# A change to a kernel

A Trainium2 kernel in raw Bass. Each change is traced through the code before it is run; then its result is given, and at the end why.

## The inputs

From the reference program:

~~~python
kernel_name = 'mk_seq_postln_d1_jaxref_r4_5f8911'
~~~

The reference program's inputs, by name, type and shape:

~~~text
L0_attn_x: float32 [4, 1024, 256]
L0_attn_Wq: float32 [256, 256]
L0_attn_bq: float32 [256]
L0_attn_Wdown: float32 [256, 64]
L0_attn_bdown: float32 [64]
L0_attn_Wup: float32 [64, 512]
L0_attn_bup: float32 [512]
L0_attn_Wout: float32 [256, 256]
L0_attn_bout: float32 [256]
L0_ffn_Wg: float32 [8, 256]
L0_ffn_W1: float32 [8, 1024, 256]
L0_ffn_b1: float32 [8, 1024]
L0_ffn_Wo: float32 [256, 512]
L0_ffn_bo: float32 [256]
~~~

## The kernel

This version passes the check below. Parts that the changes do not touch are left out, as marked.

~~~python
from contextlib import ExitStack
import numpy as np
import concourse.bass as bass
from concourse import mybir
F32 = mybir.dt.float32
BF16 = mybir.dt.bfloat16
U32 = mybir.dt.uint32
I32 = mybir.dt.int32
ALU = mybir.AluOpType
ACT = mybir.ActivationFunctionType
AX = mybir.AxisListType
P = 128
N, D = 4096, 256
NC = D // P
H, DH = 16, 16
HG = H * H
LAT = 64
E, HID = 8, 512
TOPK = 2
T = N // P
GT = 4
NG = T // GT
U = 2 * GT
BR = 256
CAP = N + BR
NB = N * TOPK // BR + E - 1
ZROW = E * CAP
# ... lines 28 to 45 stand in the diff
        "iota8": np.ascontiguousarray(np.broadcast_to(np.arange(E, dtype=np.float32), (P, E))),
        "base8": np.ascontiguousarray(np.broadcast_to(np.arange(E, dtype=np.float32) * CAP, (P, E))),
        "iotab": np.ascontiguousarray(np.broadcast_to(np.arange(NB, dtype=np.float32), (P, NB))),
    }
def bc(ap, shape):
    return ap.broadcast_to(shape)
def postln_kernel(nc, d, out):
    with ExitStack() as ctx:
        def sb(name, shape, dt=F32):
            return ctx.enter_context(nc.sbuf_tensor(name, shape, dt))
        def psum(name, shape):
            return ctx.enter_context(nc.psum_tensor(name, shape, F32))
        def sem(name):
            return ctx.enter_context(nc.semaphore(name))
        routed_x = nc.dram_tensor("routed_x", (ROWS, D), F32, kind="Internal").ap()
        x1_dram = nc.dram_tensor("x1_dram", (T, P, D), F32, kind="Internal").ap()
        routed_y = nc.dram_tensor("routed_y", (NB * BR, D), F32, kind="Internal").ap()
        eye = sb("eye", [P, P])
        before = sb("before", [P, P])
        ones = sb("ones_sb", [P, P])
        before_b = sb("before_b", [P, P], BF16)
# ... lines 67 to 73 stand in the diff
        wup = sb("wup", [LAT + 1, 2 * D])
        bq = sb("bq", [1, D])
        wout = sb("wout", [P, NC, D])
# ... lines 77 to 87 left out
        def sb1(name, shape, dt=F32):
            return stage1.enter_context(nc.sbuf_tensor(name, shape, dt))
        w1_raw = sb1("w1_raw", [P, NC * 2 * HID])
        xt = sb1("xt", [P, GT, NC, P])
# ... lines 92 to 106 stand in the diff
        osum = sb1("osum", [P, D])
        onorm = sb1("onorm", [P, 2, D])
# ... lines 109 to 134 left out
        posi = sb1("posi", [P, 2, GT, TOPK], U32)
# ... lines 136 to 151 left out
        CH = HID // P
        b1 = sb("b1", [P, E, 2, CH])
# ... lines 154 to 178 left out
        of_expert = vprod_all[:, 1024:1024 + T * TOPK * E].rearrange("p (k e) -> p k e", e=E)
        res3 = vprod_all[:, 0:2048].rearrange("p (b t n) -> p b t n", b=2, t=GT)
        o3 = vprod_all[:, 2048:4096].rearrange("p (b t n) -> p b t n", b=2, t=GT)
        ps_qk = psum("ps_qk", [P, 512])
        ps_v = psum("ps_v", [P, 512])
        ps_s = psum("ps_s", [P, 512])
# ... lines 185 to 208 stand in the diff
        y_ready, ln_step = sem("y_ready"), sem("ln_step")
        rstd_ready, x1_ready = sem("rstd_ready"), sem("x1_ready")
        v_copied, lat_ones, count_consts, consts_in = sem("v_copied"), sem("lat_ones"), sem("count_consts"), sem("consts_in")
        x1t_ready, x1t_copied, x1_stored = sem("x1t_ready"), sem("x1t_copied"), sem("x1_stored")
        logits_ready, gexp_ready, route_step = sem("logits_ready"), sem("gexp_ready"), sem("route_step")
        count_ready = sem("count_ready")
# ... lines 215 to 221 stand in the diff
        table_step, zeros_set, tails_zeroed = sem("table_step"), sem("zeros_set"), sem("tails_zeroed")
        wo_hi_done, wo_lo_done = sem("wo_hi_done"), sem("wo_lo_done")
# ... lines 224 to 230 left out
        gathered = [[sem(f"gathered{k}{n}") for n in range(GT)] for k in range(2)]
        xr_in = [[sem(f"xr_in{k}{n}") for n in range(GT)] for k in range(2)]
# ... lines 233 to 239 stand in the diff
        LATE_LOADS = 4
        TABLE = 24
        GATED = 3 * CH
        hidden_bank = [ps_qk, ps_v, ps_s, ps_t]
        block = ctx.enter_context(nc.Block())
        def after_waits(eng):
            eng.sem_inc(waits_met, 1)
        def slots(eng, slot):
            for j in range(U):
                slot(0, j, False)
            with eng.Fori(1, T // U) as m:
                for j in range(U):
                    slot(m, j, True)
            for j in range(U):
                slot(T // U, j, False)
        def tile_of(m, j, lag, steady):
            lag += 2
            t = m * U + (j - lag)
            return t, (j - lag) % U, steady or 0 <= t < T, (lambda k: steady or t >= k)
        def weight_chunks(m, j, steady):
            if j % GT == GT - 1:
                g, first = m * 2 + j // GT, 0
            elif j % GT == 0:
                g, first = m * 2 + j // GT - 1, 2
# ... lines 264 to 278 stand in the diff
                    slot(m, j, False)
            with eng.Fori(2, NB // 3) as m:
                for j in range(3):
                    slot(m, j, True)
# ... lines 283 to 287 left out
        def group_slots(eng, slot):
# ... lines 289 to 294 left out
            slot(NG // 2, 0, False)
        def late_group(m, j, lag, steady):
            g = m * 2 + (j - lag)
            return g, (j - lag) % 2, steady or 0 <= g < NG, (lambda k: steady or g >= k)
        @block.sync
# ... lines 300 to 306 stand in the diff
                sp.dma_start(buf[:], d[name]).then_inc(consts_in, 16)
                if name == "eye":
                    for t in range(2, GT):
                        sp.dma_start(xt[:, t], d["xT"][t]).then_inc(xt_in[t], 16)
            def slot(m, j, steady):
                t, jt, live, past = tile_of(m, j, 0, steady)
                if live:
                    if past(GT):
                        sp.wait_ge(ln_step, LN * (t - GT) + 1)
                    sp.dma_start(xtok[:, jt % GT], d["x"][t]).then_inc(x_in[jt % GT], 16)
                t, jt, live, past = tile_of(m, j, -2, steady)
                if live and past(GT):
                    sp.wait_ge(qkv_ready, t - GT + 1)
                    sp.dma_start(xt[:, jt % GT], d["xT"][t]).then_inc(xt_in[jt % GT], 16)
                t, jt, live, past = tile_of(m, j, 4, steady)
                if live:
                    sp.wait_ge(x1_ready, t + 1)
                    sp.dma_start(x1_dram[t], x1[:, jt]).then_inc(x1_stored, 16)
                    sp.wait_ge(x1_stored, 16 * (t + 1))
                    after_waits(sp)
                if j % GT == 1 and (steady or m * 2 + j // GT < E):
                    g = m * 2 + j // GT
                    if steady or g > 0:
                        sp.wait_ge(w1_lo_done, W1C * g)
                    sp.dma_start(w1_raw[:], d["w1"][g]).then_inc(w1_in, 16)
                if not steady and m == 0 and j == GT:
                    for name, buf in (("b1", b1), ("wo", wo_raw), ("bo", bo), ("iotab", iotab)):
                        sp.dma_start(buf[:], d[name]).then_inc(w2_in, 16)
            slots(sp, slot)
            sp.wait_ge(zeros_set, 1)
            sp.dma_start(routed_x[ZROW:ZROW + BR].rearrange("(r p) d -> p r d", p=P), zeros[:]).then_inc(tails_zeroed, 16)
            sp.wait_ge(table_step, 1)
            for e in range(E):
                end = sp.value_load(tab_end[0:1, e:e + 1], min_val=e * CAP, max_val=e * CAP + N)
# ... lines 341 to 347 stand in the diff
                if live:
                    if past(3):
                        sp.wait_ge(x_lo_done, b - 2)
                    src = sp.value_load(tab_row[0:1, bass.ds(b, 1)], min_val=0, max_val=ROWS - BR)
                    sp.dma_start(xrow[:, jb], routed_x[bass.ds(src, BR)].rearrange("(r p) d -> p r d", p=P)
                                 ).then_inc(xrow_in[jb], 16)
                b, jb, live, past = block_of(m, j, 3, steady)
                if live:
                    sp.wait_ge(yrow_biased, b + 1)
# ... lines 357 to 359 left out
            def group_slot(m, j, steady):
                g, k, live, past = late_group(m, j, 0, steady)
                if live:
                    for n in range(GT):
                        if past(2):
                            sp.wait_ge(mixed_first, GT * (g - 2) + n + 1)
                        sp.dma_start(xr[:, k, n], x1_dram[g * GT + n]).then_inc(xr_in[k][n], 16)
            group_slots(sp, group_slot)
            for k in range(2):
                sp.wait_ge(stored[k], 16 * NG // 2)
        @block.tensor
        def _(pe):
            def latent(m, j, t, jt, past):
                pe.wait_ge(xt_in[jt % GT], 16 * rounds(m, j, -2))
                if past(1):
                    pe.wait_ge(lat_copied, t)
                if past(2):
                    pe.wait_ge(v_copied, t - 1)
# ... lines 378 to 387 stand in the diff
                pe.matmul(ps_qk[:, D:2 * D], lat[:, jt % 2], wup[:, 0:D], start=True, stop=True)
                pe.matmul(ps_v[:, 0:D], lat[:, jt % 2], wup[:, D:2 * D], start=True, stop=True).then_inc(qkv_ready, 1)
            pe.wait_ge(w_in, 16 * WEIGHT_LOADS)
            pe.wait_ge(wq_in, 16)
# ... lines 392 to 401 left out
            def slot(m, j, steady):
# ... lines 403 to 407 left out
                t, jt, live, past = tile_of(m, j, 1, steady)
                if live:
                    b = jt % 2
# ... lines 411 to 417 stand in the diff
                t, jt, live, past = tile_of(m, j, 3, steady)
                if live:
                    pe.wait_ge(norm_step, NORM * (t + 1))
# ... lines 421 to 428 left out
                if live:
# ... lines 430 to 432 left out
                    if not steady:
                        pe.wait_ge(ot_copied, min(t + 2, T))
# ... lines 435 to 441 left out
                if live:
                    pe.wait_ge(ot_copied, t + 1)
                    if past(1):
                        pe.wait_ge(ln_step, LN * (t - 1) + 1)
                    for c in range(NC):
                        pe.matmul(ps_y[:, 0:D], ot[:, c], wout[:, c], start=(c == 0), stop=False)
                    mm = pe.matmul(ps_y[:, 0:D], ones[0:1, :], bout[:], start=False, stop=True)
# ... lines 449 to 455 stand in the diff
                    for k in range(GT):
                        for kk in range(k):
                            pe.matmul(ps_pos[:, k], ones_b[:], member[:, kk], start=(kk == 0), stop=False)
                        pe.matmul(ps_pos[:, k], before_b[:], member[:, k], start=(k == 0), stop=True)
                    for k in range(GT):
                        mm = pe.matmul(ps_tot, ones_b[:], member[:, k], start=(k == 0), stop=(k == GT - 1))
                    mm.then_inc(count_ready, 1)
                for g, c in weight_chunks(m, j, steady)[1:]:
                    weights_left(g, c)
                t, jt, live, past = tile_of(m, j, 5, steady)
# ... lines 466 to 472 stand in the diff
            slots(pe, slot)
            pe.wait_ge(w1_lo_done, W1C * E)
# ... lines 475 to 478 left out
            pe.wait_ge(gexp_ready, NG)
# ... lines 480 to 525 left out
        def _(act):
            act.dma_start(xt[:, 0], d["xT"][0]).then_inc(xt_in[0], 16)
            act.dma_start(wq[:], d["wq"]).then_inc(wq_in, 16)
            act.wait_ge(w_in, 16 * WEIGHT_LOADS)
            def copy_latent(t, jt, past):
                act.wait_ge(lat_ready, t + 1)
                if past(2):
                    act.wait_ge(qkv_ready, t - 1)
                act.activation(lat[0:LAT, jt % 2], ps_lat, ACT.Identity, bias=bdown[:]).then_inc(lat_copied, 1)
            def copy_weights_left(g, c):
                act.wait_ge(w1_left, g * W1C + c + 1)
                act.copy(w1_lo[:, bass.ds(g, 1), c * 512:(c + 1) * 512].rearrange("p o n -> p (o n)"), ps_o[:]).then_inc(w1_lo_done, 1)
            def slot(m, j, steady):
                if not steady and m == 0 and j == 3:
                    act.wait_ge(consts_in, 16 * CONST_LOADS)
                    act.activation(eye_neg[:], eye[:], ACT.Copy, scale=-1.0).then_inc(eye_neg_set, 1)
                t, jt, live, past = tile_of(m, j, 4, steady)
                if live:
# ... lines 544 to 549 stand in the diff
                    act.activation(mean_shift[:], neg_mean[:], ACT.Copy, scale=inverse).then_inc(shift_step, 1)
                    act.wait_ge(shift_step, 2 * t + 2)
                    act.activation(x1[:, jt], res[:, jt % 2], ACT.Identity, bias=mean_shift[:],
                                   scale=inverse).then_inc(x1_ready, 1)
                for g, c in weight_chunks(m, j, steady)[:1]:
                    copy_weights_left(g, c)
                q, k, live, past = group_of(m, j, steady)
# ... lines 557 to 568 stand in the diff
                    if past(2):
                        act.wait_ge(x1t_ready, t - 1)
                    if past(1):
                        act.wait_ge(y_ready, t)
                    act.copy(ot[:].rearrange("p c k -> p (c k)"), ps_t[:, 0:D]).then_inc(ot_copied, 1)
                t, jt, live, past = tile_of(m, j, 5, steady)
                if live:
# ... lines 576 to 578 left out
                    act.copy(x1t[:].rearrange("p c k -> p (c k)"), ps_t[:, D:2 * D]).then_inc(x1t_copied, 1)
                if j % GT == 2 and (steady or m * 2 + j // GT < NG):
                    g = m * 2 + j // GT
                    act.wait_ge(w1_in, 16 * (g + 1))
                    act.copy(w1_hi[:, g], w1_raw[:]).then_inc(w1_hi_done, 1)
                t, jt, live, past = tile_of(m, j, -2, steady)
                if live:
                    if past(1):
                        act.wait_ge(qkv_ready, t)
                    copy_latent(t, jt, past)
# ... lines 589 to 594 stand in the diff
                    act.copy(v[:, jt % GT], ps_v[:, 0:D]).then_inc(v_copied, 1)
                for g, c in weight_chunks(m, j, steady)[1:]:
                    copy_weights_left(g, c)
                t, jt, live, past = tile_of(m, j, 1, steady)
# ... lines 599 to 607 stand in the diff
            act.copy(eye_b[:], eye[:]).then_inc(eye_b_set, 1)
            act.wait_ge(table_step, TABLE)
            def block_slot(m, j, steady):
                b, jb, live, past = block_of(m, j, 1, steady)
                if live:
# ... lines 613 to 615 left out
                    act.copy(xsplit[:, jb, 0], xrow[:, jb].rearrange("p r n -> p (r n)")).then_inc(x_hi_done, 1)
                b, jb, live, past = block_of(m, j, 2, steady)
                if live:
                    e = act.value_load(tab_expert[0:1, bass.ds(b, 1)], min_val=0, max_val=E - 1)
                    for c in range(CH):
# ... lines 621 to 623 left out
                        act.activation(sig[:, c], hidden_bank[c][:, BR:2 * BR], ACT.Sigmoid,
                                       bias=b1[:, bass.ds(e, 1), 1, c:c + 1].rearrange("p o n -> p (o n)")).then_inc(sig_ready, 1)
                b, jb, live, past = block_of(m, j, 1, steady)
                if live:
# ... lines 628 to 630 left out
                    act.copy(xts[:, jb].rearrange("p s c n -> p (s c n)"), ps_xt).then_inc(xt_copied, 1)
                b, jb, live, past = block_of(m, j, 3, steady)
                if live:
# ... lines 634 to 636 left out
                    act.copy(yrow[:, jb].rearrange("p r n -> p (r n)"), ps_y[:]).then_inc(yrow_copied, 1)
# ... lines 638 to 643 left out
            act.wait_ge(table_step, TABLE)
            group_slots(act, group_slot)
# ... lines 646 to 707 stand in the diff
                    pool.wait_ge(ln_step, LN * (t + 1))
# ... lines 709 to 717 stand in the diff
            pool.wait_ge(w2_in, 16 * LATE_LOADS)
            pool.wait_ge(table_step, TABLE)
            def block_slot(m, j, steady):
                b, jb, live, past = block_of(m, j, 1, steady)
                if live:
# ... lines 723 to 725 left out
                    pool.tensor_tensor(xsplit[:, jb, 1], xrow[:, jb].rearrange("p r n -> p (r n)"),
                                       xsplit[:, jb, 0], ALU.subtract).then_inc(x_lo_done, 1)
                b, jb, live, past = block_of(m, j, 3, steady)
                if live:
                    pool.wait_ge(yrow_copied, b + 1)
                    pool.tensor_tensor(yrow[:, jb], yrow[:, jb],
                                       bo[:].rearrange("p (o n) -> p o n", o=1).broadcast_to([P, BR // P, D]),
                                       ALU.add).then_inc(yrow_biased, 1)
# ... lines 734 to 736 left out
            def group_slot(m, j, steady):
                g, k, live, past = late_group(m, j, 0, steady)
                if live:
# ... lines 740 to 742 left out
                    pool.tensor_copy(pick[:, k], pos[:, bass.ds(g * GT, GT)]).then_inc(picked, 1)
                    pool.wait_ge(picked, g + 1)
                    for n in range(GT):
                        if past(2):
                            pool.wait_ge(mixed, GT * (g - 2) + n + 1)
                        after_waits(pool)
                        for s in range(TOPK):
                            pool.indirect_dma_start(
                                yg[:, k, n, s], None, routed_y,
                                bass.IndirectOffsetOnAxis(ap=pick[:, k, n, s:s + 1], axis=0)).then_inc(gathered[k][n], 16)
# ... lines 753 to 757 left out
                    pool.tensor_tensor(rstd3[:, k], veps3[:], mhalf3[:], ALU.pow).then_inc(rstd3_ready, 1)
            group_slots(pool, group_slot)
# ... lines 760 to 766 stand in the diff
                t, jt, live, past = tile_of(m, j, 0, steady)
                t1, jt1, live1, past1 = tile_of(m, j, 1, steady)
                t2, jt2, live2, past2 = tile_of(m, j, 2, steady)
                t3, jt3, live3, past3 = tile_of(m, j, 3, steady)
# ... lines 771 to 814 stand in the diff
                if live2:
                    dve.wait_ge(norm_step, NORM * t2 + 1)
                    dve.reciprocal(zinv[:], zsum[:]).then_inc(norm_step, 1)
# ... lines 818 to 842 stand in the diff
                    for n in range(GT):
                        dve.max(top[:, n], score[:, n]).then_inc(route_step, 1)
                if live3:
                    dve.wait_ge(y_ready, t3 + 1)
                    dve.wait_ge(x_in[jt3 % GT], 16 * rounds(m, j, 3))
                    if past3(2):
                        dve.wait_ge(x1_ready, t3 - 1)
                    if past3(1):
                        dve.wait_ge(ln_step, LN * t3)
                    dve.tensor_tensor(res[:, b3], ps_y[:, 0:D], xtok[:, jt3 % GT], ALU.add).then_inc(ln_step, 1)
                if routed:
                    dve.wait_ge(route_step, at + 9)
                    after_waits(dve)
# ... lines 856 to 865 stand in the diff
                    dve.tensor_copy(topf[:], topi[:, :, 0:TOPK]).then_inc(route_step, 1)
                    dve.scalar_tensor_tensor(out=vsum[:], in0=top[:, :, 0], scalar=GATE_EPS, in1=top[:, :, 1],
                                             op0=ALU.add, op1=ALU.add).then_inc(route_step, 1)
# ... lines 869 to 874 stand in the diff
                        dve.tensor_tensor(onehot[:, :, s], iota8[:].rearrange("p (o e) -> p o e", o=1).broadcast_to([P, GT, E]),
                                          topf[:, :, s:s + 1].broadcast_to([P, GT, E]), ALU.is_equal).then_inc(route_step, 1)
                    dve.wait_ge(route_step, at + 15)
                    dve.reciprocal(vinv[:], vsum[:]).then_inc(route_step, 1)
                    dve.wait_ge(route_step, at + 17)
                    dve.tensor_tensor(member[:], onehot[:, :, 0], onehot[:, :, 1], ALU.add).then_inc(route_step, 1)
                    dve.wait_ge(route_step, at + 18)
                    dve.tensor_tensor(comb[:, bass.ds(q * GT, GT)], top[:, :, 0:TOPK],
                                      vinv[:].rearrange("p (t o) -> p t o", o=1).broadcast_to([P, GT, TOPK]),
                                      ALU.mult).then_inc(route_step, 1)
                if routed:
                    dve.wait_ge(count_ready, q + 1)
                    run_b = run[:].rearrange("p (o e) -> p o e", o=1).broadcast_to([P, GT, E])
                    dve.tensor_tensor(pos8[:], ps_pos, run_b, ALU.add).then_inc(route_step, 1)
                if routed:
                    dve.wait_ge(route_step, at + 21)
                    for s in range(TOPK):
                        ins = dve.tensor_tensor(pos_sel[:, :, s], onehot[:, :, s], pos8[:], ALU.mult)
                    ins.then_inc(route_step, 1)
                    dve.tensor_tensor(run[:], run[:], ps_tot, ALU.add).then_inc(route_step, 1)
                    dve.wait_ge(route_step, at + 22)
                    dve.tensor_reduce(posf[:], pos_sel[:], AX.X, ALU.add).then_inc(route_step, 1)
                    dve.wait_ge(route_step, at + 24)
                    dve.tensor_copy(posi[:, k], posf[:]).then_inc(route_step, 1)
                    dve.tensor_copy(pos_x[:, bass.ds(q * GT, GT)], posf[:])
                    dve.tensor_copy(choice[:, bass.ds(q * GT, GT)], topf[:]).then_inc(pos_kept, 1)
                if live2:
                    dve.wait_ge(vprod_pool, t2 + 1)
                    dve.wait_ge(vprod_dve, t2 + 1)
                    dve.tensor_reduce(osum[:], vprod[:], AX.X, ALU.add).then_inc(norm_step, 1)
# ... lines 905 to 985 left out
            def group_slot(m, j, steady):
                g, k, live, past = late_group(m, j, 0, steady)
                if live:
                    for step in range(GT + 3):
                        n = step
                        if n < GT:
# ... lines 992 to 995 left out
                            dve.scalar_tensor_tensor(out=res3[:, k, n], in0=yg[:, k, n, 0], scalar=comb[:, bass.ds(g * GT + n, 1), 0],
                                                     in1=xr[:, k, n], op0=ALU.mult, op1=ALU.add).then_inc(mixed_first, 1)
                        n = step - 1
                        if 0 <= n < GT:
                            dve.wait_ge(mixed_first, GT * g + n + 1)
                            dve.scalar_tensor_tensor(out=res3[:, k, n], in0=yg[:, k, n, 1], scalar=comb[:, bass.ds(g * GT + n, 1), 1],
                                                     in1=res3[:, k, n], op0=ALU.mult, op1=ALU.add).then_inc(mixed, 1)
# ... lines 1003 to 1009 left out
                        if 0 <= n < GT:
                            dve.wait_ge(stats_ready, GT * g + n + 1)
                            after_waits(dve)
# ... lines 1013 to 1016 left out
                    dve.tensor_scalar(veps3[:], mv3[:, k, :, 1], LN_EPS, None, ALU.add).then_inc(veps3_ready, 1)
                g, k, live, past = late_group(m, j, 1, steady)
                if live:
                    dve.wait_ge(rstd3_ready, g + 1)
                    if past(2):
                        dve.wait_ge(stored[k], 16 * (m + (j - 1) // 2))
                    for n in range(GT):
                        ins = dve.tensor_scalar(o3[:, k, n], res3[:, k, n], mv3[:, k, n, 0:1], rstd3[:, k, n:n + 1],
# ... lines 1025 to 1036 stand in the diff
        return a.reshape(NC, P, -1).transpose(1, 0, 2)
# ... lines 1038 to 1048 stand in the diff
        "w1": g["ffn_W1"].transpose(0, 2, 1).reshape(E, NC, P, 2 * HID).transpose(0, 2, 1, 3).reshape(E, P, NC * 2 * HID),
        "b1": g["ffn_b1"].reshape(E, 2, HID // P, P).transpose(3, 0, 1, 2),
        "wo": g["ffn_Wo"].T.reshape(HID // P, P, D).transpose(1, 0, 2),
# ... lines 1052 to 1067 left out
~~~

## The check

Each version is built for the chip and then run in the instruction-level simulator with its race detector on. The run must end, and the outputs must be finite and agree with the reference within bounds. A version can fail by a data race, a semaphore race, a deadlock, NaN or inf, wrong values, a read of memory that it has not written, or a refusal by the build. The simulator fills memory that was never written with NaN and refuses most reads of bytes that still belong to an earlier tile.

## Change 1, to the kernel above

~~~diff
--- before.py
+++ after.py
@@ -28,18 +28,10 @@
 ROWS = ZROW + BR
 LN_EPS, GATE_EPS = 1e-5, 1e-9
 QUARTER = DH ** -0.5
-DIMS = (8, 7, 6, 6)
-HEADS = (12, 10, 10, 9)
-FILL_DIMS = 11
-DRAIN_HEADS = 12
+DIMS = 9
+HEADS = 8
 def shape_constants():
-    inv = (np.float32(1.0) / np.power(np.float32(10000.0), np.arange(0, DH, 2, dtype=np.float32) / np.float32(DH))).astype(np.float32)
-    ang = np.arange(1024, dtype=np.float32)[:, None] * inv[None, :]
-    cos, sin = np.cos(ang).astype(np.float32), np.sin(ang).astype(np.float32)
-    rope = np.stack([np.concatenate([cos, cos], 1), np.concatenate([-sin, sin], 1)], 1)
-    rope = rope.reshape(U, P, 2 * DH).transpose(1, 0, 2)
     return {
-        "rope": np.ascontiguousarray(rope),
         "eye": np.eye(P, dtype=np.float32),
         "before": np.triu(np.ones((P, P), np.float32), 1),
         "ones": np.ones((P, P), np.float32),
@@ -67,7 +59,6 @@
         ones_b = sb("ones_b", [P, P], BF16)
         iota8 = sb("iota8", [P, E])
         base8 = sb("base8", [P, E])
-        rope = sb("rope", [P, U, 2 * DH])
         wq = sb("wq", [P, NC, D])
         wdown = sb("wdown", [P, NC, LAT])
         bdown = sb("bdown", [LAT, 1])
@@ -92,15 +83,13 @@
         xtok = sb1("xtok", [P, GT, D])
         x1 = sb1("x1", [P, U, D])
         lat = sb1("lat", [LAT + 1, 2, P])
-        qk_cos = sb1("qk_cos", [P, 2 * D])
-        qk_sin = sb1("qk_sin", [P, 2 * D])
-        qkr = sb1("qkr", [P, 2, 2 * D])
+        qk = sb1("qk", [P, 2, 2 * D])
         v = sb1("v", [P, GT, D])
         sprod = sb1("sprod", [P, 2, DH, HG])
         smax = sb1("smax", [P, H])
         sdiff = sb1("sdiff", [P, 2, HG])
         eye_neg = sb1("eye_neg", [P, P], BF16)
-        probs = sb1("probs", [P, 2, HG])
+        probs = sb1("probs", [P, 2, HG - HEADS * H])
         zsum = sb1("zsum", [P, H])
         zinv = sb1("zinv", [P, H])
         vprod = sb1("vprod", [P, HG, H])
@@ -185,24 +174,23 @@
         ps_t = psum("ps_t", [P, 512])
         ps_o = psum("ps_o", [P, 512])
         ps_y = psum("ps_y", [P, 512])
-        ps_g = psum("ps_g", [P, 512])
+        ps_p = psum("ps_p", [P, 512])
         ps_r = psum("ps_r", [P, 512])
         ps_lat = ps_v[0:LAT, D:D + P]
         ps_xt = ps_o[:].bitcast(BF16)
-        logits = ps_g[:, 0:GT * E].rearrange("p (t e) -> p t e", e=E)
-        ps_pos = ps_r[:, 0:GT * E].rearrange("p (t e) -> p t e", e=E)
-        ps_tot = ps_r[:, GT * E:(GT + 1) * E]
-        w_in, wq_in, rope_in, before_in = sem("w_in"), sem("wq_in"), sem("rope_in"), sem("before_in")
+        logits = ps_r[:, 0:GT * E].rearrange("p (t e) -> p t e", e=E)
+        ps_pos = ps_r[:, GT * E:2 * GT * E].rearrange("p (t e) -> p t e", e=E)
+        ps_tot = ps_r[:, 2 * GT * E:(2 * GT + 1) * E]
+        w_in, wq_in, before_in, ones_in = sem("w_in"), sem("wq_in"), sem("before_in"), sem("ones_in")
         x_in = [sem(f"x_in{k}") for k in range(GT)]
         xt_in = [sem(f"xt_in{k}") for k in range(GT)]
         w1_in = sem("w1_in")
         lat_ready, lat_copied = sem("lat_ready"), sem("lat_copied")
-        qkv_ready, qk_taken = sem("qkv_ready"), sem("qk_taken")
-        rope_step = sem("rope_step")
+        qkv_ready, qk_copied = sem("qkv_ready"), sem("qk_copied")
         sprod_dve, sprod_pool = sem("sprod_dve"), sem("sprod_pool")
-        scores_ready, scores_copied = sem("scores_ready"), sem("scores_copied")
+        scores_ready = sem("scores_ready")
         max_ready, diff_ready = sem("max_ready"), sem("diff_ready")
-        exp_ready = sem("exp_ready")
+        exp_ready, exp_pool = sem("exp_ready"), sem("exp_pool")
         vprod_dve, vprod_pool = sem("vprod_dve"), sem("vprod_pool")
         norm_step = sem("norm_step")
         ot_ready, ot_copied = sem("ot_ready"), sem("ot_copied")
@@ -215,7 +203,8 @@
         w1_hi_done, w1_left, w1_lo_done = sem("w1_hi_done"), sem("w1_left"), sem("w1_lo_done")
         eye_neg_set, shift_step = sem("eye_neg_set"), sem("shift_step")
         const_set = sem("const_set")
-        scattered, pos_kept = sem("scattered"), sem("pos_kept")
+        scattered = [sem(f"scattered{n}") for n in range(GT)]
+        pos_kept = sem("pos_kept")
         stored = [sem(f"stored{k}") for k in range(2)]
         waits_met = sem("waits_met")
         w2_in = sem("w2_in")
@@ -233,7 +222,7 @@
         mixed_first, mixed = sem("mixed_first"), sem("mixed")
         stats_ready, mv_ready = sem("stats_ready"), sem("mv_ready")
         veps3_ready, rstd3_ready, out_ready = sem("veps3_ready"), sem("rstd3_ready"), sem("out_ready")
-        ROPE, NORM, LN, ROUTE = 3, 4, 4, 25
+        NORM, LN, ROUTE = 4, 4, 25
         WEIGHT_LOADS = 4
         W1C = NC * 2 * HID // 512
         CONST_LOADS = 7
@@ -264,15 +253,14 @@
             else:
                 return []
             return [(g, first), (g, first + 1)] if steady or 0 <= g < E else []
-        def dve_dims(m, j, steady):
-            return FILL_DIMS if not steady and m == 0 and j < GT else DIMS[j % GT]
-        def dve_heads(m, j, steady):
-            return DRAIN_HEADS if not steady and m == T // U else HEADS[j % GT]
         def rounds(m, j, lag):
             return m * 2 + (j - lag - 2) // GT + 1
         def group_of(m, j, steady):
             q = m * 2 + (j - 11) // GT
             return q, ((j - 11) // GT) % 2, j % GT == 3 and (steady or 0 <= q < NG), (lambda k: steady or q >= k)
+        def scatter_of(m, j, steady):
+            q, n = m * 2 + (j - 11) // GT, (j - 11) % GT
+            return q, n, ((j - 11) // GT) % 2, steady or 0 <= q < NG
         def block_slots(eng, slot):
             for m in range(2):
                 for j in range(3):
@@ -300,7 +288,6 @@
         def _(sp):
             for name, buf in (("wdown", wdown), ("bdown", bdown), ("wup", wup), ("bq", bq)):
                 sp.dma_start(buf[:], d[name]).then_inc(w_in, 16)
-            sp.dma_start(rope[:], d["rope"]).then_inc(rope_in, 16)
             sp.dma_start(xt[:, 1], d["xT"][1]).then_inc(xt_in[1], 16)
             for name, buf in (("eye", eye), ("wout", wout), ("bout", bout), ("wg", wg), ("iota8", iota8),
                               ("base8", base8), ("base8", run)):
@@ -341,7 +328,8 @@
                 sp.dma_start(routed_x[bass.ds(end, BR)].rearrange("(r p) d -> p r d", p=P),
                              zeros[:]).then_inc(tails_zeroed, 16)
             sp.wait_ge(tails_zeroed, 16 * (E + 1))
-            sp.wait_ge(scattered, 16 + 16 * T * TOPK)
+            for n in range(GT):
+                sp.wait_ge(scattered[n], 16 * TOPK * NG)
             sp.wait_ge(table_step, TABLE)
             def block_slot(m, j, steady):
                 b, jb, live, past = block_of(m, j, 0, steady)
@@ -378,10 +366,11 @@
                 for c in range(NC):
                     mm = pe.matmul(ps_lat, wdown[:, c], xt[:, jt % GT, c], start=(c == 0), stop=(c == NC - 1))
                 mm.then_inc(lat_ready, 1)
-            def qkv(t, jt, past):
-                pe.wait_ge(lat_copied, t + 1)
+            def qkv(t, jt, past, more):
+                pe.wait_ge(lat_copied, t + 2 if more else t + 1)
                 if past(1):
-                    pe.wait_ge(qk_taken, t)
+                    pe.wait_ge(qk_copied, t)
+                    pe.wait_ge(sprod_dve, t)
                 for c in range(NC):
                     pe.matmul(ps_qk[:, 0:D], xt[:, jt % GT, c], wq[:, c], start=(c == 0), stop=False)
                 pe.matmul(ps_qk[:, 0:D], ones[0:1, :], bq[:], start=False, stop=True)
@@ -411,7 +400,7 @@
                     pe.wait_ge(sprod_dve, t + 1)
                     pe.wait_ge(sprod_pool, t + 1)
                     if past(1):
-                        pe.wait_ge(scores_copied, t)
+                        pe.wait_ge(diff_ready, t)
                     for k in range(DH):
                         mm = pe.matmul(ps_s[:, 0:HG], eye[:], sprod[:, b, k], start=(k == 0), stop=(k == DH - 1))
                     mm.then_inc(scores_ready, 1)
@@ -449,7 +438,7 @@
                     mm.then_inc(y_ready, 1)
                 t, jt, live, past = tile_of(m, j, -1, steady)
                 if live:
-                    qkv(t, jt, past)
+                    qkv(t, jt, past, steady or t + 1 < T)
                 q, k, live, past = group_of(m, j, steady)
                 if live:
                     pe.wait_ge(route_step, ROUTE * q + 19)
@@ -466,7 +455,7 @@
                 if live:
                     pe.wait_ge(x1t_copied, t + 1)
                     if jt % GT == 0 and past(GT):
-                        pe.wait_ge(route_step, ROUTE * (rounds(m, j, 5) - 2) + 2)
+                        pe.wait_ge(route_step, ROUTE * (rounds(m, j, 5) - 2) + 23)
                     for c in range(NC):
                         mm = pe.matmul(logits[:, jt % GT], x1t[:, c], wg[:, c], start=(c == 0), stop=(c == NC - 1))
                     mm.then_inc(logits_ready, 1)
@@ -544,6 +533,9 @@
                     act.wait_ge(rstd_ready, t + 1)
                     if past(1):
                         act.wait_ge(x1_ready, t)
+                    if past(U):
+                        act.wait_ge(scattered[jt % GT], 16 * TOPK * (rounds(m, j, 4) - 2))
+                        act.wait_ge(x1_stored, 16 * (t - U + 1))
                     inverse = rstd[:, jt % 2:jt % 2 + 1]
                     act.activation(neg_mean[:], mv[:, jt % 2, 0:1], ACT.Copy, scale=-1.0).then_inc(shift_step, 1)
                     act.wait_ge(shift_step, 2 * t + 1)
@@ -557,12 +549,6 @@
                 if live:
                     act.wait_ge(route_step, ROUTE * q + 2)
                     act.activation(gexp[:], gdiff[:], ACT.Exp).then_inc(gexp_ready, 1)
-                t, jt, live, past = tile_of(m, j, 1, steady)
-                if live:
-                    act.wait_ge(scores_ready, t + 1)
-                    if past(2):
-                        act.wait_ge(exp_ready, t - 1)
-                    act.copy(sdiff[:, jt % 2], ps_s[:, 0:HG]).then_inc(scores_copied, 1)
                 t, jt, live, past = tile_of(m, j, 3, steady)
                 if live:
                     act.wait_ge(ot_ready, t + 1)
@@ -589,6 +575,10 @@
                 t, jt, live, past = tile_of(m, j, -1, steady)
                 if live:
                     act.wait_ge(qkv_ready, t + 1)
+                    if past(2):
+                        act.wait_ge(sprod_dve, t - 1)
+                        act.wait_ge(sprod_pool, t - 1)
+                    act.copy(qk[:, jt % 2, DIMS * H:], ps_qk[:, DIMS * H:]).then_inc(qk_copied, 1)
                     if past(GT):
                         act.wait_ge(vprod_dve, t - GT + 1)
                         act.wait_ge(vprod_pool, t - GT + 1)
@@ -599,9 +589,12 @@
                 if live:
                     act.wait_ge(diff_ready, t + 1)
                     if past(2):
-                        act.wait_ge(norm_step, NORM * (t - 1))
                         act.wait_ge(vprod_pool, t - 1)
-                    act.activation(probs[:, jt % 2], sdiff[:, jt % 2], ACT.Exp, scale=QUARTER).then_inc(exp_ready, 1)
+                    act.activation(probs[:, jt % 2], sdiff[:, jt % 2, HEADS * H:], ACT.Exp, scale=QUARTER).then_inc(exp_pool, 1)
+                    if past(1):
+                        act.wait_ge(norm_step, NORM * (t - 1) + 1)
+                        act.wait_ge(vprod_dve, t)
+                    act.activation(ps_p[:, 0:HG], sdiff[:, jt % 2], ACT.Exp, scale=QUARTER).then_inc(exp_ready, 1)
             slots(act, slot)
             act.wait_ge(w2_in, 16 * LATE_LOADS)
             act.copy(wo_hi[:], wo_raw[:]).then_inc(wo_hi_done, 1)
@@ -646,62 +639,40 @@
         @block.gpsimd
         def _(pool):
             pool.dma_start(before[:], d["before"]).then_inc(before_in, 16)
-            pool.dma_start(ones[:], d["ones"]).then_inc(scattered, 16)
+            pool.dma_start(ones[:], d["ones"]).then_inc(ones_in, 16)
             pool.memset(mhalf[:], -0.5).then_inc(const_set, 1)
             pool.wait_ge(const_set, 1)
             pool.memset(lat[LAT:LAT + 1], 1.0).then_inc(lat_ones, 1)
             pool.wait_ge(lat_ones, 1)
             pool.wait_ge(before_in, 16)
-            pool.wait_ge(scattered, 16)
+            pool.wait_ge(ones_in, 16)
             pool.tensor_copy(before_b[:], before[:]).then_inc(count_consts, 1)
             pool.tensor_copy(ones_b[:], ones[:]).then_inc(count_consts, 1)
-            copies = [(n, s) for n in range(GT) for s in range(TOPK)]
-            EARLY = 5
-            def scatter(k, n, s):
-                pool.indirect_dma_start(routed_x, bass.IndirectOffsetOnAxis(ap=posi[:, k, n, s:s + 1], axis=0),
-                                        x1[:, k * GT + n], None).then_inc(scattered, 16)
             def slot(m, j, steady):
-                if j % GT == 1 and (steady or 0 <= m * 2 + (j - 13) // GT < NG):
-                    pool.wait_ge(scattered, 16 + 16 * GT * TOPK * (m * 2 + (j - 13) // GT + 1))
                 t, jt, live, past = tile_of(m, j, 2, steady)
                 if live:
                     b = jt % 2
-                    pool.wait_ge(exp_ready, t + 1)
+                    pool.wait_ge(exp_pool, t + 1)
                     pool.wait_ge(v_copied, t + 1)
                     if past(1):
                         pool.wait_ge(norm_step, NORM * (t - 1) + 3)
-                    first = dve_heads(m, j, steady)
-                    n = H - first
+                    n = H - HEADS
                     pool.tensor_tensor(
-                        vprod[:, first * DH:].rearrange("p (h d) g -> p h d g", h=n),
-                        probs[:, b, first * H:].rearrange("p (h o g) -> p h o g", h=n, o=1).broadcast_to([P, n, DH, H]),
-                        v[:, jt % GT].rearrange("p (o g d) -> p o d g", o=1, g=H).broadcast_to([P, n, DH, H]),
+                        vprod[:, HEADS * DH:].rearrange("p (h d) g -> p h d g", h=n),
+                        probs[:, b].rearrange("p (h o g) -> p h o g", h=n, o=1).broadcast_to([P, n, DH, H]),
+                        v[:, jt % GT].rearrange("p (o d g) -> p o d g", o=1, g=H).broadcast_to([P, n, DH, H]),
                         ALU.mult).then_inc(vprod_pool, 1)
                 t, jt, live, past = tile_of(m, j, 0, steady)
                 if live:
                     b = jt % 2
-                    pool.wait_ge(rope_step, ROPE * (t + 1))
+                    pool.wait_ge(qk_copied, t + 1)
                     if past(2):
                         pool.wait_ge(scores_ready, t - 1)
-                    first = dve_dims(m, j, steady)
-                    n = DH - first
-                    qr = qkr[:, b, 0:D].rearrange("p (h o d) -> p d h o", h=H, o=1)[:, first:].broadcast_to([P, n, H, H])
-                    kr = qkr[:, b, D:2 * D].rearrange("p (o g d) -> p d o g", o=1, g=H)[:, first:].broadcast_to([P, n, H, H])
-                    pool.tensor_tensor(sprod[:, b, first:].rearrange("p d (h g) -> p d h g", h=H), qr, kr,
+                    n = DH - DIMS
+                    qr = qk[:, b, DIMS * H:D].rearrange("p (d h o) -> p d h o", h=H, o=1).broadcast_to([P, n, H, H])
+                    kr = qk[:, b, D + DIMS * H:].rearrange("p (d o g) -> p d o g", o=1, g=H).broadcast_to([P, n, H, H])
+                    pool.tensor_tensor(sprod[:, b, DIMS:].rearrange("p d (h g) -> p d h g", h=H), qr, kr,
                                        ALU.mult).then_inc(sprod_pool, 1)
-                t, jt, live, past = tile_of(m, j, 1, steady)
-                if live:
-                    pool.wait_ge(max_ready, t + 1)
-                    diff = sdiff[:, jt % 2].rearrange("p (h g) -> p h g", h=H)
-                    pool.tensor_tensor(diff, diff,
-                                       smax[:].rearrange("p (h o) -> p h o", o=1).broadcast_to([P, H, H]),
-                                       ALU.subtract).then_inc(diff_ready, 1)
-                q, k, routed, past = group_of(m, j, steady)
-                if routed:
-                    pool.wait_ge(route_step, ROUTE * (q + 1))
-                    after_waits(pool)
-                    for n, s in copies[:EARLY]:
-                        scatter(k, n, s)
                 t, jt, live, past = tile_of(m, j, 3, steady)
                 if live:
                     b = jt % 2
@@ -709,9 +680,14 @@
                     if past(2):
                         pool.wait_ge(x1_ready, t - 1)
                     pool.tensor_tensor(rstd[:, b:b + 1], veps[:, b:b + 1], mhalf[:], ALU.pow).then_inc(rstd_ready, 1)
+                q, n, k, routed = scatter_of(m, j, steady)
                 if routed:
-                    for n, s in copies[EARLY:]:
-                        scatter(k, n, s)
+                    if n == 0:
+                        pool.wait_ge(route_step, ROUTE * (q + 1))
+                        after_waits(pool)
+                    for s in range(TOPK):
+                        pool.indirect_dma_start(routed_x, bass.IndirectOffsetOnAxis(ap=posi[:, k, n, s:s + 1], axis=0),
+                                                x1[:, k * GT + n], None).then_inc(scattered[n], 16)
             slots(pool, slot)
             pool.memset(mhalf3[:], -0.5).then_inc(const_set, 1)
             pool.wait_ge(const_set, 2)
@@ -760,7 +736,6 @@
         @block.vector
         def _(dve):
             dve.memset(zeros[:], 0.0).then_inc(zeros_set, 1)
-            dve.wait_ge(rope_in, 16)
             def slot(m, j, steady):
                 if not steady and m == 0 and j == 4:
                     dve.wait_ge(consts_in, 16 * CONST_LOADS)
@@ -771,44 +746,34 @@
                 b, b1, b2, b3 = jt % 2, jt1 % 2, jt2 % 2, jt3 % 2
                 q, k, routed, _ = group_of(m, j, steady)
                 at = ROUTE * q
-                dims, heads = dve_dims(m, j, steady), dve_heads(m, j, steady)
                 if routed:
                     dve.wait_ge(logits_ready, GT * (q + 1))
                     dve.tensor_reduce(gmax[:], logits[:], AX.X, ALU.max).then_inc(route_step, 1)
                 if live:
-                    dve.wait_ge(qkv_ready, t + 1)
-                    if past(1):
-                        dve.wait_ge(rope_step, ROPE * t)
-                    qk = ps_qk[:].rearrange("p (h d) -> p h d", h=2 * H)
-                    dve.tensor_tensor(
-                        qk_cos[:].rearrange("p (h d) -> p h d", h=2 * H), qk,
-                        rope[:, jt, 0:DH].rearrange("p (o d) -> p o d", o=1).broadcast_to([P, 2 * H, DH]),
-                        ALU.mult).then_inc(rope_step, 1)
+                    dve.wait_ge(qk_copied, t + 1)
+                    if past(2):
+                        dve.wait_ge(scores_ready, t - 1)
+                    qr = ps_qk[:, 0:DIMS * H].rearrange("p (d h o) -> p d h o", h=H, o=1).broadcast_to([P, DIMS, H, H])
+                    kr = qk[:, b, D:D + DIMS * H].rearrange("p (d o g) -> p d o g", o=1, g=H).broadcast_to([P, DIMS, H, H])
+                    dve.tensor_tensor(sprod[:, b, 0:DIMS].rearrange("p d (h g) -> p d h g", h=H), qr, kr,
+                                      ALU.mult).then_inc(sprod_dve, 1)
                 if routed:
                     dve.wait_ge(route_step, at + 1)
                     dve.tensor_tensor(gdiff[:], logits[:], gmax[:].rearrange("p (t o) -> p t o", o=1).broadcast_to([P, GT, E]),
                                       ALU.subtract).then_inc(route_step, 1)
-                if live:
-                    for half in range(2):
-                        a, z = half * DH // 2, (1 - half) * DH // 2
-                        ins = dve.tensor_tensor(
-                            qk_sin[:].rearrange("p (h d) -> p h d", h=2 * H)[:, :, a:a + DH // 2],
-                            qk[:, :, z:z + DH // 2],
-                            rope[:, jt, DH + a:DH + a + DH // 2].rearrange("p (o d) -> p o d", o=1)
-                            .broadcast_to([P, 2 * H, DH // 2]), ALU.mult)
-                        ins.then_inc(rope_step, 1) if half == 0 else ins.then_inc(qk_taken, 1)
                 if live2:
                     dve.wait_ge(exp_ready, t2 + 1)
                     if past2(1):
                         dve.wait_ge(norm_step, NORM * t2)
-                    dve.tensor_reduce(zsum[:], probs[:, b2].rearrange("p (h g) -> p h g", h=H), AX.X,
+                    dve.tensor_reduce(zsum[:], ps_p[:, 0:HG].rearrange("p (h g) -> p h g", h=H), AX.X,
                                       ALU.add).then_inc(norm_step, 1)
-                if live:
-                    dve.wait_ge(qk_taken, t + 1)
-                    if past(2):
-                        dve.wait_ge(sprod_pool, t - 1)
-                        dve.wait_ge(sprod_dve, t - 1)
-                    dve.tensor_tensor(qkr[:, b], qk_cos[:], qk_sin[:], ALU.add).then_inc(rope_step, 1)
+                if live2:
+                    dve.wait_ge(v_copied, t2 + 1)
+                    dve.tensor_tensor(
+                        vprod[:, 0:HEADS * DH].rearrange("p (h d) g -> p h d g", h=HEADS),
+                        ps_p[:, 0:HEADS * H].rearrange("p (h o g) -> p h o g", h=HEADS, o=1).broadcast_to([P, HEADS, DH, H]),
+                        v[:, jt2 % GT].rearrange("p (o d g) -> p o d g", o=1, g=H).broadcast_to([P, HEADS, DH, H]),
+                        ALU.mult).then_inc(vprod_dve, 1)
                 if routed:
                     dve.wait_ge(gexp_ready, q + 1)
                     dve.tensor_reduce(gz[:], gexp[:], AX.X, ALU.add).then_inc(route_step, 1)
@@ -818,25 +783,9 @@
                 if routed:
                     dve.wait_ge(route_step, at + 3)
                     dve.reciprocal(gzinv[:], gz[:]).then_inc(route_step, 1)
-                if live:
-                    dve.wait_ge(rope_step, ROPE * (t + 1))
-                    if past(2):
-                        dve.wait_ge(scores_ready, t - 1)
-                    qr = qkr[:, b, 0:D].rearrange("p (h o d) -> p d h o", h=H, o=1)[:, 0:dims].broadcast_to([P, dims, H, H])
-                    kr = qkr[:, b, D:2 * D].rearrange("p (o g d) -> p d o g", o=1, g=H)[:, 0:dims].broadcast_to([P, dims, H, H])
-                    dve.tensor_tensor(sprod[:, b, 0:dims].rearrange("p d (h g) -> p d h g", h=H), qr, kr,
-                                      ALU.mult).then_inc(sprod_dve, 1)
-                if routed:
                     dve.wait_ge(route_step, at + 4)
                     dve.tensor_tensor(score[:], gexp[:], gzinv[:].rearrange("p (t o) -> p t o", o=1).broadcast_to([P, GT, E]),
                                       ALU.mult).then_inc(route_step, 1)
-                if live2:
-                    dve.wait_ge(v_copied, t2 + 1)
-                    dve.tensor_tensor(
-                        vprod[:, 0:heads * DH].rearrange("p (h d) g -> p h d g", h=heads),
-                        probs[:, b2, 0:heads * H].rearrange("p (h o g) -> p h o g", h=heads, o=1).broadcast_to([P, heads, DH, H]),
-                        v[:, jt2 % GT].rearrange("p (o g d) -> p o d g", o=1, g=H).broadcast_to([P, heads, DH, H]),
-                        ALU.mult).then_inc(vprod_dve, 1)
                 if routed:
                     dve.wait_ge(route_step, at + 5)
                     after_waits(dve)
@@ -856,10 +805,10 @@
                     for n in range(GT):
                         dve.max_index(topi[:, n], top[:, n], score[:, n]).then_inc(route_step, 1)
                 if live1:
-                    dve.wait_ge(scores_copied, t1 + 1)
+                    dve.wait_ge(scores_ready, t1 + 1)
                     if past1(1):
                         dve.wait_ge(diff_ready, t1)
-                    dve.tensor_reduce(smax[:], sdiff[:, b1].rearrange("p (h g) -> p h g", h=H), AX.X,
+                    dve.tensor_reduce(smax[:], ps_s[:, 0:HG].rearrange("p (h g) -> p h g", h=H), AX.X,
                                       ALU.max).then_inc(max_ready, 1)
                 if routed:
                     dve.wait_ge(route_step, at + 13)
@@ -869,6 +818,14 @@
                 if live3:
                     dve.wait_ge(ln_step, LN * t3 + 1)
                     dve.bn_stats(stats[:], res[:, b3]).then_inc(ln_step, 1)
+                if live1:
+                    dve.wait_ge(max_ready, t1 + 1)
+                    if past1(2):
+                        dve.wait_ge(exp_ready, t1 - 1)
+                    dve.tensor_tensor(sdiff[:, b1].rearrange("p (h g) -> p h g", h=H),
+                                      ps_s[:, 0:HG].rearrange("p (h g) -> p h g", h=H),
+                                      smax[:].rearrange("p (h o) -> p h o", o=1).broadcast_to([P, H, H]),
+                                      ALU.subtract).then_inc(diff_ready, 1)
                 if routed:
                     dve.wait_ge(route_step, at + 14)
                     for s in range(TOPK):
@@ -1025,12 +982,13 @@
                                                 ALU.subtract, ALU.mult)
                     ins.then_inc(out_ready, 1)
             group_slots(dve, group_slot)
-_CONSTANTS = ("rope", "eye", "before", "ones", "iota8", "base8")
 def arrange(inputs):
     g = {k.split("_", 1)[1]: np.asarray(v) for k, v in inputs.items()}
     x = g["attn_x"].reshape(T, P, D)
-    wup = g["attn_Wup"].reshape(LAT, H, 2, DH).transpose(0, 2, 1, 3).reshape(LAT, 2 * D)
-    bup = g["attn_bup"].reshape(H, 2, DH).transpose(1, 0, 2).reshape(2 * D)
+    wup = g["attn_Wup"].reshape(LAT, H, 2, DH).transpose(0, 2, 3, 1).reshape(LAT, 2 * D)
+    bup = g["attn_bup"].reshape(H, 2, DH).transpose(1, 2, 0).reshape(2 * D)
+    wq = g["attn_Wq"].reshape(D, H, DH).transpose(0, 2, 1).reshape(D, D)
+    bq = g["attn_bq"].reshape(H, DH).T.reshape(1, D)
     def rows(a, n):
         return np.broadcast_to(a, (P, n))
     def chunks(a):
@@ -1038,11 +996,11 @@
     d = {
         "x": x,
         "xT": x.reshape(T, P, NC, P).transpose(0, 3, 2, 1),
-        "wq": chunks(g["attn_Wq"]),
+        "wq": chunks(wq),
         "wdown": chunks(g["attn_Wdown"]),
         "bdown": g["attn_bdown"].reshape(LAT, 1),
         "wup": np.concatenate([wup, bup.reshape(1, 2 * D)], 0),
-        "bq": g["attn_bq"].reshape(1, D),
+        "bq": bq,
         "wout": chunks(g["attn_Wout"]),
         "bout": g["attn_bout"].reshape(1, D),
         "wg": chunks(g["ffn_Wg"].T),
~~~

### Trace

1. Hunks in the diff's order.
- Constants: `DIMS = 9`, `HEADS = 8` become scalars; the rope table goes.
- SBUF: `rope`, `qk_cos`, `qk_sin`, `qkr` go; `qk` [P, 2, 512] arrives; `probs` shrinks to [P, 2, 128].
- PSUM: `ps_g` becomes `ps_p`; `logits`, `ps_pos`, `ps_tot` all sit in `ps_r`, at columns 0:32, 32:64, 64:72.
- Semaphores: `qk_copied`, `exp_pool`, `ones_in` and a list `scattered[n]` arrive; `rope_in`, `qk_taken`, `rope_step`, `scores_copied` go.
- Sync: the rope load goes; the final wait is per `scattered[n]`.
- Tensor: `qkv` waits `lat_copied` at `t + 2 if more else t + 1`, plus `qk_copied` and `sprod_dve`; the score matmul waits `diff_ready`; the logits wait moves to `+ 23`.
- Scalar: waits on `scattered` and `x1_stored` before `x1`; the score copy goes; a `qk` copy and a second Exp into `ps_p` arrive.
- GpSimd: fixed head and dim splits, no subtract, scatters spread over slots.
- Vector: `sprod` reads `ps_qk` and `qk`; `zsum` and `vprod` read `ps_p`; the max and the subtract read `ps_s`.
- Host: `wq`, `bq`, `wup`, `bup` are reordered to (d, h).

2. Does dropping rope change the scores? `sprod` pairs h with g inside one partition, that is, within one token, so both sides carried the same rotation. A rotation common to q and k leaves the sum over d unchanged. The table's row depended on `jt` and the partition only, never on the head. The values hold.

3. Do the layouts agree? `wup` with `transpose(0, 2, 3, 1)` gives (2, DH, H), so k columns are d*16+g and v columns d*16+g. `wq` becomes (D, DH, H), and `bq` is `.T` of (H, DH). The vector engine reads q from `ps_qk[:, 0:144]` and k from `qk[:, b, 256:400]`. The GpSimd reads q at 144:256 and k from 400. The copy `qk[:, jt % 2, DIMS * H:]` fills 144:512, which covers every SBUF read. `v` is viewed as `p (o d g)`, matching the new weights.

4. New operands. The vector `sprod` has one PSUM input (`ps_qk`) and one SBUF input; `vprod` has `ps_p` and `v`. Its subtract has `ps_s` and `smax`. Each stays at one PSUM tensor input, which is the limit the Trainium skill's PSUM page gives. GpSimd operands are `qk`, `probs`, `v`, all SBUF. The ScalarE writes `ps_p` in fp32. All legal.

5. Now the changed `qkv` wait, with `tile_of` worked by hand. `lag += 2` then `t = m * U + (j - lag)`. Lag -2 gives t = mU + j; lag -1 gives t = mU + j - 1. So in slot j of m = 0, the latent work is for tile j and `qkv` is for tile j - 1.
- Slot 0: PE latent(0); ACT `copy_latent(0)`; lag -1 gives t = -1, not live.
- Slot 1: latent tile 1, `qkv` tile 0.
For `qkv(0)`, `more` is `steady or t + 1 < T`, that is 1 < 32, true. The line becomes `pe.wait_ge(lat_copied, 2)`.

6. Question: who takes `lat_copied` to 2? The printed increment is in `copy_latent`, one per call, so value 2 needs `copy_latent(1)`. Its caller in the scalar slot is printed and lies between two hunks:
`t, jt, live, past = tile_of(m, j, -2, steady)`
`if past(1):`
`act.wait_ge(qkv_ready, t)`
`copy_latent(t, jt, past)`
For slot 1, t = 1 and `past(1)` is `steady or t >= 1`, true. ACT therefore waits `qkv_ready` >= 1 before `copy_latent(1)`.

7. Who takes `qkv_ready` to 1? The increment is on the last matmul of `qkv`, `.then_inc(qkv_ready, 1)`, after the wait at the head of `qkv(0)`. So `qkv(0)` waits for `copy_latent(1)`, and `copy_latent(1)` waits for `qkv(0)`. Each engine's stream is in order, so neither can pass its wait.

8. Might the old lines of 584 to 588 be altered by some hunk? The hunk `-557,12 +549,6` ends at old line 568 and leaves an offset of -14. The next hunk is `-589,6 +575,10`, also offset -14. Nothing between is added or removed, so the ACT wait stands.

9. Was the pair sound before? Then `qkv(0)` waited `lat_copied` 1, met by `copy_latent(0)`, which has no `qkv_ready` wait as `past(1)` is false at t = 0. It then released `copy_latent(1)`. The order was qkv(t-1) first, copy of latent t second. The new wait demands the reverse order while the old one is still in force. Both guard the same bank: `ps_lat` is `ps_v[0:LAT, D:D + P]`, and `qkv` writes `ps_v[:, 0:D]`.

10. Could another increment rescue it? The PE lines 392 to 401 and 403 to 407 are left out, but they run on the tensor engine and `copy_latent` is defined in the scalar block. The scalar lines before slot 1's `copy_latent` are printed or in the diff, apart from 576 to 578, which lie under lag 5 and are not live at slot 1 (t = 1 - 7). No second increment is shown. A middle trip, t = 9, gives the same cycle: `qkv(8)` wants 10, and the copy of latent 9 wants `qkv_ready` 9.

11. Remaining places, briefly. `ps_p` is rewritten after `norm_step` 4(t-1)+1 and `vprod_dve` t, covering the previous `zsum` and `vprod`. `ps_s` is rewritten after `diff_ready` t, the last reader of tile t-1. `scattered[n]` totals 16*2*8 per n, matching `16 * TOPK * NG`. The logits wait `+ 23` counts both `ps_pos` and `ps_tot` readers through the route steps, since `run` is the 23rd increment. None of these is reached.

12. Weighing. The cycle between `qkv(0)` and `copy_latent(1)` is certain on every schedule and sits in the second slot, before any output. With scores, norm and routing all downstream of `qkv_ready`, the run should stall there. The forecast is a deadlock.

Verdict before the run: it deadlocks (chance of passing: 3 in 100).

### Result

The version deadlocked.

~~~text
DeadlockException: Deadlock detected!
simulate(): machine quiescent with 31 timeline(s) still parked — deadlock:
  core 0 I-3984: parked on SemWait { wait: SyncWait { sync_type: semaphore, id: 115, ant_name: Some("qkv_ready"), wait_mode: sem_ge_imm, wait_value: Some(1), wait_reg: None }, receive_overhead_ns: 4 }
  core 0 I-5423: parked on SemWait { wait: SyncWait { sync_type: semaphore, id: 116, ant_name: Some("qk_copied"), wait_mode: sem_ge_imm, wait_value: Some(1), wait_reg: None }, receive_overhead_ns: 35 }
  core 0 I-6111: parked on SemWait { wait: SyncWait { sync_type: semaphore, id: 116, ant_name: Some("qk_copied"), wait_mode: sem_ge_imm, wait_value: Some(1), wait_reg: None }, receive_overhead_ns: 7 }
  core 0 I-71: parked on SemWait { wait: SyncWait { sync_type: semaphore, id: 115, ant_name: Some("qkv_ready"), wait_mode: sem_ge_imm, wait_value: Some(1), wait_reg: None }, receive_overhead_ns: 0 }
  core 0 I-801: parked on SemWait { wait: SyncWait { sync_type: semaphore, id: 114, ant_name: Some("lat_copied"), wait_mode: sem_ge_imm, wait_value: Some(2), wait_reg: None }, receive_overhead_ns: 29 }
[cut]
~~~

## Trying a fix

Steps 5 to 7 found it: I-801 parks on `lat_copied` 2, I-3984 or I-71 on `qkv_ready` 1. Deleting the scalar wait keeps the new order. Also, `scatter_of` starts at group -1 and misses tiles 29 to 31; late `scattered` counts race. The message is cut.

~~~diff
--- before.py
+++ after.py
@@ -235,10 +235,11 @@
             eng.sem_inc(waits_met, 1)
         def slots(eng, slot):
-            for j in range(U):
-                slot(0, j, False)
-            with eng.Fori(1, T // U) as m:
+            for m in range(2):
+                for j in range(U):
+                    slot(m, j, False)
+            with eng.Fori(2, T // U) as m:
                 for j in range(U):
                     slot(m, j, True)
-            for j in range(U):
+            for j in range(U + GT - 1):
                 slot(T // U, j, False)
         def tile_of(m, j, lag, steady):
@@ -570,6 +571,4 @@
                 t, jt, live, past = tile_of(m, j, -2, steady)
                 if live:
-                    if past(1):
-                        act.wait_ge(qkv_ready, t)
                     copy_latent(t, jt, past)
                 t, jt, live, past = tile_of(m, j, -1, steady)
@@ -685,5 +684,7 @@
                     if n == 0:
                         pool.wait_ge(route_step, ROUTE * (q + 1))
-                        after_waits(pool)
+                    later = q * GT + n + GT + 1
+                    pool.wait_ge(x1_ready, later if steady else min(later, T))
+                    after_waits(pool)
                     for s in range(TOPK):
                         pool.indirect_dma_start(routed_x, bass.IndirectOffsetOnAxis(ap=posi[:, k, n, s:s + 1], axis=0),
~~~

`copy_latent(1)` now needs only `lat_ready`, so `qkv(0)` proceeds; `lat` stays guarded by `qkv_ready` t - 1. Unrolling m = 1 drops group -1 and negative waits; three drain slots scatter tiles 29 to 31. The `x1_ready` wait puts each scatter after the scalar wait that does not count it, including tiles 30 and 31. Left-out lines that test `steady`, or assume 40 slots, remain the risk; a pass is somewhat likelier than not. Chance of passing: 66 in 100.

The patched version passed the check.

The run confirms that the three hunks together pass the check; no hunk was tested alone, and the patched version was not run on a chip. The patch cures the deadlock and keeps the raised wait. It gives up one looped trip, and its new wait holds a scatter until `x1` four tiles later is written, or the last `x1` for tiles 28 to 31; the `x1_ready` wait ahead of `rstd` already did so for tiles 0 to 25. Restoring `t + 1` in `qkv` would be another place to break the cycle.

## Why change 1 failed

An engine's stream is in order, so an unmet wait holds everything behind it, increments included; this comes from the code and the message. Before the change, `lat_copied` at t + 1 asked only for a copy that no later `qkv` held back. A chip would hang too: the Trainium skill's page on debugging hangs names an unsatisfiable set of semaphore waits as a cause.

The trace in hindsight. The forecast of a deadlock was right. Steps 5 to 7 decided it. Step 10 touched left-out tensor lines; I-801 parked on `lat_copied` 2 settles that nothing there met it.

Step 11 closed the scatters on a total alone. The total holds (16*2*8 = 256 per `scattered[n]`), but not the tiles: in the failing code, `steady or 0 <= q < NG` at m = 1, j = 0 to 2 gives q = -1, n = 1 to 3, before `posi` is written, and the final loop reaches q = 7 only at j = 7 with n = 0. The failing run stopped before this second fault. The patched version mends it along with the deadlock, and no run showed it alone.

Step 11 also left out the order of the counts. In the failing code the last `x1_ready` wait ahead of `rstd` asks for 30, so the scatter of tile 27 is ordered neither after the scalar wait for tile 31, which does not count it, nor after the increments that this wait counts. By the code this is a semaphore race, which the added `x1_ready` wait removes; no run showed it either.

To carry over. When a change raises the value of a wait, find the increment that supplies the new value and read the waits ahead of it on its own engine; if one needs work behind the raised wait, the two engines deadlock.
